# Folding the data-ready semaphores of the attention, similarity and MLP stages into the bank-free counters, with increments on the producing instructions

A Trainium2 kernel in raw Bass, reviewed for correctness before it was run.

## The reference

~~~python
import numpy as np
import jax
import jax.numpy as jnp
def _softmax(x, axis=-1):
    return jax.nn.softmax(x, axis=axis)
def _gelu(x):
    return jax.nn.gelu(x, approximate=True)
def _silu(x):
    return jax.nn.silu(x)
def _sigmoid(x):
    return jax.nn.sigmoid(x)
def _layernorm(x, axis=-1, eps=1e-05):
    m = jnp.mean(x, axis=axis, keepdims=True)
    v = jnp.var(x, axis=axis, keepdims=True)
    return (x - m) / jnp.sqrt(v + eps)
def _scatter_add(tgt, idx, src, axis=0):
    return tgt.at[idx].add(src)
def _segment_sum(src, seg, n):
    return jax.ops.segment_sum(src, seg, n)
kernel_name = 'mk_seq_preln_d1_jaxref_r4_5c32e5'
def setup_inputs(seed: int=0):
    np.random.seed(seed)
    _w = jnp.asarray
    def _L0_attn_setup():
        import jax, jax.numpy as jnp
        import numpy as np
        B, T, D, C = (4, 2048, 256, 64)
        key = jax.random.key(seed)
        k1, k2, k3 = jax.random.split(key, 3)
        out = jax.random.normal(k1, (B, T, D), jnp.float32)
        W_write = jax.random.normal(k2, (D, D), jnp.float32) / np.float32(np.sqrt(D))
        W_read = jax.random.normal(k3, (D, D), jnp.float32) / np.float32(np.sqrt(D))
        decay = jnp.float32(4.6)
        log_alpha = jnp.log(jnp.float32(0.03))
        return {'out': out, 'W_write': W_write, 'W_read': W_read, 'decay': decay, 'log_alpha': log_alpha}
    _L0_attn_in = _L0_attn_setup()
    def _L0_ffn_setup():
        import jax, jax.numpy as jnp
        import numpy as np
        HID = 256
        INTER = 1024
        RDIM = 128
        HEADS = 4
        NUM_EXPERTS = 4096
        NUM_KEYS = 128
        TOPK = 8
        B, T = (2, 512)
        key = jax.random.key(seed)
        ks = jax.random.split(key, 8)
        s = lambda fan_in: 1.0 / np.sqrt(fan_in)
        return {'hidden_states': jax.random.normal(ks[0], (B, T, HID), jnp.float32), 'Wq': jax.random.normal(ks[1], (HEADS * RDIM, HID), jnp.float32) * s(HID), 'keys': jax.random.normal(ks[2], (HEADS, NUM_KEYS, 2, RDIM // 2), jnp.float32) * s(RDIM // 2), 'down_embed': jax.random.normal(ks[3], (NUM_EXPERTS, HID), jnp.float32) * 0.02, 'up_embed': jax.random.normal(ks[4], (NUM_EXPERTS, HID), jnp.float32) * 0.02, 'Wg': jax.random.normal(ks[5], (INTER, HID), jnp.float32) * s(HID), 'Wu': jax.random.normal(ks[6], (INTER, HID), jnp.float32) * s(HID), 'Wd': jax.random.normal(ks[7], (HID, INTER), jnp.float32) * s(INTER)}
    _L0_ffn_in = _L0_ffn_setup()
    _d = {'L0_attn_out': _L0_attn_in['out'], 'L0_attn_W_write': _L0_attn_in['W_write'], 'L0_attn_W_read': _L0_attn_in['W_read'], 'L0_attn_decay': _L0_attn_in['decay'], 'L0_attn_log_alpha': _L0_attn_in['log_alpha'], 'L0_ffn_Wq': _L0_ffn_in['Wq'], 'L0_ffn_keys': _L0_ffn_in['keys'], 'L0_ffn_down_embed': _L0_ffn_in['down_embed'], 'L0_ffn_up_embed': _L0_ffn_in['up_embed'], 'L0_ffn_Wg': _L0_ffn_in['Wg'], 'L0_ffn_Wu': _L0_ffn_in['Wu'], 'L0_ffn_Wd': _L0_ffn_in['Wd']}
    _x0 = _d['L0_attn_out']
    _d['L0_attn_out'] = jax.random.normal(jax.random.fold_in(jax.random.key(seed), 1), (8, 512, 256), dtype=_x0.dtype)
    del _x0
    return _d
def reference(L0_attn_out, L0_attn_W_write, L0_attn_W_read, L0_attn_decay, L0_attn_log_alpha, L0_ffn_Wq, L0_ffn_keys, L0_ffn_down_embed, L0_ffn_up_embed, L0_ffn_Wg, L0_ffn_Wu, L0_ffn_Wd):
    def _L0_attn_ref(out, W_write, W_read, decay, log_alpha):
        import jax, jax.numpy as jnp
        import numpy as np
        B, T, D, C = (4, 2048, 256, 64)
        Bd, Td, Dd = out.shape
        nC = Td // C
        out32 = out.astype(jnp.float32)
        gamma = jax.nn.sigmoid(decay)
        log_gamma = jnp.log(gamma)
        v = out32 @ W_write.T
        wk = jnp.pad(out32[:, :-1], ((0, 0), (1, 0), (0, 0)))
        rk = out32
        p = jnp.arange(C)
        diffs = jnp.maximum(p[:, None] - 1 - p[None, :], 0)
        causal = (p[:, None] > p[None, :]).astype(jnp.float32)
        M = jnp.exp(diffs * log_gamma) * causal
        dec_inter = gamma ** p
        gw = gamma ** (C - 1 - p)
        gC = gamma ** C
        def chunk(x):
            return x.reshape(Bd, nC, C, Dd).transpose(1, 0, 2, 3)
        rk_c, wk_c, v_c = (chunk(rk), chunk(wk), chunk(v))
        def body(W, xs):
            r, w, vv = xs
            inter = jnp.einsum('bde,bce->bcd', W, r) * dec_inter[None, :, None]
            S = jnp.einsum('bcd,bed->bce', r, w)
            intra = jnp.einsum('bce,bed->bcd', S * M, vv)
            W_new = gC * W + jnp.einsum('bcd,bce->bde', vv * gw[None, :, None], w)
            return (W_new, inter + intra)
        W0 = jnp.zeros((Bd, Dd, Dd), jnp.float32)
        _, reads = jax.lax.scan(body, W0, (rk_c, wk_c, v_c))
        reads = reads.transpose(1, 0, 2, 3).reshape(Bd, Td, Dd)
        alpha = jnp.exp(log_alpha)
        return out + alpha * (reads @ W_read.T).astype(out.dtype)
    def _L0_ffn_ref(hidden_states, Wq, keys, down_embed, up_embed, Wg, Wu, Wd):
        import jax, jax.numpy as jnp
        import numpy as np
        HID = 256
        INTER = 1024
        RDIM = 128
        HEADS = 4
        NUM_EXPERTS = 4096
        NUM_KEYS = 128
        TOPK = 8
        B, T = (2, 512)
        b, t, _ = hidden_states.shape
        q = hidden_states @ Wq.T
        q = q.reshape(b, t, 2, HEADS, RDIM // 2)
        q = jnp.transpose(q, (2, 0, 1, 3, 4))
        sim = jnp.einsum('pbthn,hkpn->pbthk', q, keys)
        sx, ix = jax.lax.top_k(sim[0], TOPK)
        sy, iy = jax.lax.top_k(sim[1], TOPK)
        all_scores = (sx[..., :, None] + sy[..., None, :]).reshape(b, t, HEADS, TOPK * TOPK)
        all_indices = (ix[..., :, None] * NUM_KEYS + iy[..., None, :]).reshape(b, t, HEADS, TOPK * TOPK)
        scores, pk = jax.lax.top_k(all_scores, TOPK)
        indices = jnp.take_along_axis(all_indices, pk, axis=-1)
        down = down_embed[indices]
        up = up_embed[indices]
        w = jnp.einsum('btd,bthkd->bthk', hidden_states, down)
        w = jax.nn.silu(w) * jax.nn.softmax(scores, axis=-1)
        experts_states = jnp.einsum('bthk,bthkd->btd', w, up)
        mlp = jax.nn.silu(hidden_states @ Wg.T) * (hidden_states @ Wu.T) @ Wd.T
        return mlp + experts_states
    x = L0_attn_out
    x = x + _L0_attn_ref(_layernorm(x, axis=-1), L0_attn_W_write, L0_attn_W_read, L0_attn_decay, L0_attn_log_alpha)
    x = x + _L0_ffn_ref(_layernorm(x, axis=-1), L0_ffn_Wq, L0_ffn_keys, L0_ffn_down_embed, L0_ffn_up_embed, L0_ffn_Wg, L0_ffn_Wu, L0_ffn_Wd)
    return x
_drawn_inputs = setup_inputs
def setup_inputs(seed=0):
    import zlib
    import numpy as np
    out = dict(_drawn_inputs(seed))
    spreads = {}
    factors = {'L0_ffn_Wq': 8.0, 'L0_ffn_keys': 8.0, 'L0_ffn_down_embed': 8.0, 'L0_ffn_up_embed': 8.0}
    for name, (base, spread) in spreads.items():
        noise = np.random.default_rng([zlib.crc32(name.encode()), seed]).standard_normal(out[name].shape)
        drawn = base * np.exp(spread * noise) if base else spread * noise
        out[name] = jnp.asarray(drawn.astype(out[name].dtype))
    for name, factor in factors.items():
        out[name] = (out[name] * factor).astype(out[name].dtype)
    return out
~~~

## The kernel before

This version passed the check below.

Parts that the change does not touch are left out, as marked.

~~~python
from contextlib import ExitStack
import concourse.bass as bass
from concourse import mybir
ALU = mybir.AluOpType
ACT = mybir.ActivationFunctionType
F32, F16, I32, U32 = mybir.dt.float32, mybir.dt.float16, mybir.dt.int32, mybir.dt.uint32
AX_X = mybir.AxisListType.X
P = 128
NB, T, D = 8, 512, 256
NQ = T // P
KC = D // P
INTER, NIC = 1024, 1024 // P
HEADS, NK, TOPK, HALF = 4, 128, 8, 64
PAIRS = HEADS * TOPK
NE = 4096
NI = NE // P
TH = T // 2
TQ = TH // NQ
EPS = 1e-5
X_SCALE = 2.0 ** 10
W_SCALE = 2.0 ** 14
P_SCALE = 2.0 ** 12
RSQRT_SEED = 0x5F3759DF
EXPONENT = 0x7F800000
PIECE = 1024
NPIECE = 2 * KC * NE // PIECE
TABLE_AT = 8
RANKS_BEFORE = 6
MAX_SEQ = (1, 5)
SPLITS = {5: range(0, NPIECE // 2), 6: range(NPIECE // 2, NPIECE)}
LOOK = 2 * KC * NE // (MAX_SEQ[1] - MAX_SEQ[0])
HALVES = ((0, 0), (0, 1), (1, 0))
def dense_kernel(nc, x, wwrite, wreadT, decay, log_alpha, wq, keys, emb, wg, wu, wd,
                 ident_d, diffs_d, causal_d, iota_d, rank_d, qmask_d, x2_d, tab_d, x1_d, out):
    ctx = ExitStack()
    with ctx:
        ARENA = 36520
        X1_AT = NQ * D + KC * (T + 2) + NQ * D + NQ * T - P * 6 + T + KC * D
        SECOND = X1_AT + NQ * D + 16 * P + 2 * NI * TH + 5 * 4 * D
        arena = ctx.enter_context(nc.sbuf_tensor("arena", [P, ARENA], F32))
        embs = ctx.enter_context(nc.sbuf_tensor("embs", [P, 2 * KC * NE], F32))
        ident = ctx.enter_context(nc.sbuf_tensor("ident", [P, P], F32))
        iota = ctx.enter_context(nc.sbuf_tensor("iota", [P, P], F16))
        rank = ctx.enter_context(nc.sbuf_tensor("rank", [P, TOPK], F32))
        qmask = ctx.enter_context(nc.sbuf_tensor("qmask", [P, NQ], F32))
        scal = ctx.enter_context(nc.sbuf_tensor("scal", [P, 64], F32))
        bank = [ctx.enter_context(nc.psum_tensor(f"bank{i}", [P, 512], F32)) for i in range(8)]
        sems = {}
        def sem(name):
            if name not in sems:
                sems[name] = ctx.enter_context(nc.semaphore(name))
# ... lines 52 to 138 left out
        KF, WG, WU, WD_, DN, UP = range(6)
        mx, mxr, pw, rp, ws = (8 * n for n in range(5))
        SIM_OUT, GATE_IN, H_SCALE, MLP_OUT, Z_IN, PROB, EXP_OUT = range(40, 47)
        DEC, LA, NEG, POS, NAB, EXPN, LNN, LOGG, ALPHA = range(48, 57)
# ... lines 143 to 153 left out
        def _(sp):
            def load_x(b):
                sp.dma_start(xin, at(x_q, b).rearrange("o t q d -> (o t) q d")).then_inc(sem("x_in"), 16)
            load_x(0)
            for dst, src in ((ident[:, :], ident_d), (ww_sb, wwrite.rearrange("(k p) d -> p k d", p=P)),
# ... lines 159 to 165 left out
            sp.dma_start(raw_gu[:, KC * INTER:2 * KC * INTER], wu).then_inc(sem("mlp_in"), 16)
            sp.dma_start(raw_wd, wd).then_inc(sem("mlp_in"), 16)
            def prefetch(b):
                sp.wait_ge(sem("xin_used"), b + 1)
                load_x(b + 1)
            def store_x2(b):
                sp.wait_ge(sem("x2_lo"), 2 * b + 2)
                sp.dma_start(x2_d[bass.ds(b, 1)].rearrange("o p s k t -> (o p) s k t"), x2s).then_inc(sem("x2_out"), 16)
            def store_rows(b):
                sp.wait_ge(sem("x1m"), NQ * b + NQ)
                sp.dma_start(at(x1_q, b).rearrange("o t q d -> (o t) q d"), x1m).then_inc(sem("x1_out"), 16)
            def store_table(b):
                sp.wait_ge(sem("tab_ij"), b + 1)
                sp.wait_ge(sem("tab_lo"), b + 1)
                for h in range(2):
                    sp.dma_start(tab_d[bass.ds(b, 1), h].rearrange("o p n t -> (o p) n t"),
# ... lines 182 to 192 left out
            sp.wait_ge(sem("kf_lo"), 1)
            sp.wait_ge(sem("decay_tab"), 1)
            sp.wait_ge(sem("wc"), 1)
            for n in range(4):
                sp.dma_start(raw_emb[:, n * LOOK:(n + 1) * LOOK], emb[:, n * LOOK:(n + 1) * LOOK]).then_inc(sem("emb_in"), 16)
            sequence(0, first=True)
            with sp.Fori(1, NB - 2) as b:
                sequence(b)
            sequence(NB - 2, last=True)
            sp.wait_ge(sem("t2_full"), 2 * NB)
            sp.wait_ge(sem("x1"), 2 * NB)
            sp.wait_ge(sem("x2_out"), 16 * NB)
            sp.wait_ge(sem("tab_out"), 2 * 16 * (NB - 2))
            def load_tile(b, h):
                src = x2_d[bass.ds(b, 1)].rearrange("o p s k (q t) -> (o p) (s k q) t", q=NQ)[:, :, h * TQ:(h + 1) * TQ]
                sp.dma_start(x2_sb[:, h].rearrange("p s k (q t) -> p (s k q) t", q=NQ), src).then_inc(sem(f"x2_in{h}"), 16)
            def load_tab(b, h):
# ... lines 210 to 251 left out
        def _(pe):
# ... lines 253 to 264 left out
            def bank_free(n, b, k):
                pe.wait_ge(sem(f"att_free{n}"), 6 * b + k)
            def transpose_rows(src, b, k, ready, full):
                pe.wait_ge(sem(ready), b + 1)
                for kc in range(KC):
                    bank_free(kc, b, k)
                    for q in range(NQ):
                        last = pe.transpose(bank[kc][:, q * P:(q + 1) * P], src[:, q, kc * P:(kc + 1) * P], ident[:, :])
                    last.then_inc(sem(full), 1)
            def t1(b):
                transpose_rows(xhat, b, 0, "xhat", "t1_full")
            def values_scores(b):
                pe.wait_ge(sem("xT"), 2 * b + 2)
                pe.wait_ge(sem("wc"), 1)
                for n in range(2):
                    bank_free(n, b, 1)
                    for q in (2 * n, 2 * n + 1):
                        for k in range(KC):
                            last = pe.matmul(bank[n][:, (q % 2) * D:(q % 2 + 1) * D], xT[:, k, 1 + q * P:1 + (q + 1) * P],
                                             wc[:, k, :], start=(k == 0), stop=(k == KC - 1))
                    last.then_inc(sem("v_full"), 1)
                for s in range(NQ):
                    bank_free(s % 2, b, 2 + s // 2)
                    for k in range(KC):
                        last = pe.matmul(bank[s % 2][:, 0:T - P * s], xT[:, k, s * P:(s + 1) * P], xT[:, k, 1 + s * P:1 + T],
                                         start=(k == 0), stop=(k == KC - 1))
                    last.then_inc(sem("s_full"), 1)
            def reads(b):
                pe.wait_ge(sem("v"), 2 * b + 2)
                pe.wait_ge(sem("masked"), NQ * b + NQ)
                for n in range(2):
                    bank_free(n, b, 4)
                    for q in (2 * n, 2 * n + 1):
                        for s in range(q + 1):
                            last = pe.matmul(bank[n][:, (q % 2) * D:(q % 2 + 1) * D], att[s][:, (q - s) * P:(q - s + 1) * P],
                                             v_sb[:, s, :], start=(s == 0), stop=(s == q))
                    last.then_inc(sem("r_full"), 1)
            def t2(b):
                transpose_rows(x2n, b, 5, "x2n", "t2_full")
            def similarities(b):
                pe.wait_ge(sem("x2_lo"), 2 * b + 2)
                for q in range(NQ):
                    for n in range(2):
                        pe.wait_ge(sem(f"sim_free{n}"), (6 - n) * b + q)
                        last = three(bank[2 + n][:, :], lambda s, k: x2s[:, s, k, q * P:(q + 1) * P],
                                     lambda s, k: kf_s[:, s, k, n * 512:(n + 1) * 512])
                        last.then_inc(sem("sim_full"), 1)
# ... lines 312 to 320 left out
            def mlp_up(b, c):
                pe.wait_ge(sem(f"mlp_free{c % 2}"), 4 * b + c // 2)
                for g in range(2):
                    last = three(bank[4 + 2 * (c % 2) + g][:, :], lambda s, k: wgu_s[:, s, g, k, c * P:(c + 1) * P],
                                 lambda s, k: x2s[:, s, k])
                last.then_inc(sem("gu_full"), 1)
            def mlp_down(b):
                for n in range(2):
                    pe.wait_ge(sem(f"sim_free{n}"), (6 - n) * b + 5 - n)
                    for q in (2 * n, 2 * n + 1):
                        last = three(bank[2 + n][:, (q % 2) * D:(q % 2 + 1) * D],
                                     lambda s, k: h_s[:, s, k, q * P:(q + 1) * P],
                                     lambda s, k: wd_s[:, s, k, :], ks=NIC,
                                     each=(lambda k: pe.wait_ge(sem("h_lo"), NIC * b + k + 1)) if q == 0 else None)
                    last.then_inc(sem("down_full"), 1)
            def table_t(b, n, bank_sem, uses):
# ... lines 337 to 380 left out
            def sequence(b, first=False, last=False):
# ... lines 382 to 399 left out
                else:
                    for n in range(2):
                        pe.wait_ge(sem(f"att_free{n}"), 6 * NB)
                    for g in range(8):
                        scatter(0, 0, g)
# ... lines 405 to 422 left out
            for s in range(8, 16):
                scatter(0, 0, s)
            pe.wait_ge(sem("sim_free0"), 6 * NB)
            pe.wait_ge(sem("sim_free1"), 5 * NB)
            pe.wait_ge(sem("emb_lo"), NPIECE)
# ... lines 428 to 431 left out
            for n in range(2):
                pe.wait_ge(sem(f"mlp_free{n}"), 4 * NB)
            tile(0, 0, 2, table_at=TABLE_AT)
            tile(0, 1, 2)
# ... lines 436 to 441 left out
        def _(act):
            def copy(dst, src, scale=1.0):
                return act.activation(dst, src, ACT.Copy, scale=scale)
            act.wait_ge(sem("scal_chain"), 3)
# ... lines 446 to 450 left out
            act.wait_ge(sem("wc_full"), 1)
            copy(wc.rearrange("p k d -> p (k d)"), bank[0][:, :], col(ALPHA)).then_inc(sem("wc"), 1)
            act.wait_ge(sem("scal_chain"), 4)
            act.activation(decay_tab, diffs, ACT.Exp, scale=col(LOGG)).then_inc(sem("act_scal"), 1)
            def normalise(dst, src, b, ready, done):
                act.wait_ge(sem(ready), b + 1)
                act.wait_ge(sem("r_full"), 2 * b + (2 if done == "x2n" else 0))
                act.sem_inc(sem("act_steps"), 1)
                for q in range(NQ):
                    last = act.activation(dst[:, q], src[:, q], ACT.Identity, bias=r0[:, q:q + 1], scale=r2[:, q:q + 1])
                last.then_inc(sem(done), 1)
            def xT_out(b):
                for k in range(KC):
                    act.wait_ge(sem("t1_full"), 2 * b + k + 1)
                    copy(xT[:, k, 1:1 + T], bank[k][:, :]).then_inc(sem("xT"), 1)
                    act.wait_ge(sem("xT"), 2 * b + k + 1)
                    act.sem_inc(sem(f"att_free{k}"), 1)
            def v_out(b):
                for n in range(2):
                    act.wait_ge(sem("v_full"), 2 * b + n + 1)
                    copy(v_sb[:, 2 * n:2 * n + 2].rearrange("p q d -> p (q d)"), bank[n][:, :]).then_inc(sem("v"), 1)
                    act.wait_ge(sem("v"), 2 * b + n + 1)
                    act.sem_inc(sem(f"att_free{n}"), 1)
            def x2_hi(b):
                act.wait_ge(sem("x2_out"), 16 * b)
                for k in range(KC):
                    act.wait_ge(sem("t2_full"), 2 * b + k + 1)
                    act.activation(x2s[:, 0, k], bank[k][:, :], ACT.Copy, scale=X_SCALE).then_inc(sem("x2_hi"), 1)
            def sim_out(b, q):
                for n in range(2):
                    act.wait_ge(sem("sim_full"), 8 * b + 2 * q + n + 1)
                    if n == 0 and q == 0:
                        act.wait_ge(sem("topped"), NQ * b)
                    copy(sim[:, q, 4 * n:4 * n + 4].rearrange("p g k -> p (g k)"), bank[2 + n][:, :],
                         col(SIM_OUT)).then_inc(sem("sim"), 1)
                    act.wait_ge(sem("sim"), 8 * b + 2 * q + n + 1)
                    act.sem_inc(sem(f"sim_free{n}"), 1)
            def silu_gate(b, c):
                act.wait_ge(sem("gu_full"), NIC * b + c + 1)
                act.wait_ge(sem(f"mlp_free{c % 2}"), 4 * b + c // 2)
                act.activation(gate[:, c % 2], bank[4 + 2 * (c % 2)][:, :], ACT.Silu, scale=col(GATE_IN)).then_inc(sem("gate"), 1)
            def h_hi(b, c):
                act.wait_ge(sem("h32"), NIC * b + c + 1)
                act.wait_ge(sem("down_full"), 2 * b)
                copy(h_s[:, 0, c], h32[:, c % 2]).then_inc(sem("h_hi"), 1)
            def exp_scores(b):
                act.wait_ge(sem("esub"), b + 1)
                act.activation(esub, esub, ACT.Exp).then_inc(sem("exped"), 1)
            def tab_hi(b, n):
# ... lines 500 to 503 left out
                act.activation(tab16[:, 2], bank[n][:, 2 * P:3 * P].rearrange("p (h t) -> p h t", h=2),
                               ACT.Copy, scale=P_SCALE).then_inc(sem("tab_hi"), 1)
            normalise(xhat, xin, 0, "ln1", "xhat")
            act.wait_ge(sem("kf_full"), 1)
            for k in range(4):
                copy(kf32[:, k * 512:(k + 1) * 512], bank[4 + k][:, :]).then_inc(sem("kf32"), 1)
            xT_out(0)
            v_out(0)
            act.wait_ge(sem("w_scales"), 1)
            act.wait_ge(sem("kf32"), 4)
            kp, gp, up_, dp = weight_parts(0)
            copy(kp, kf32, col(ws + KF)).then_inc(sem("w_hi"), 1)
            copy(gp, raw_gu[:, 0:KC * INTER], col(ws + WG)).then_inc(sem("w_hi"), 1)
            copy(up_, raw_gu[:, KC * INTER:], col(ws + WU)).then_inc(sem("u_hi"), 1)
            act.wait_ge(sem("u_hi"), 1)
            copy(raw_gu[:, KC * INTER:], raw_gu[:, KC * INTER:], col(ws + WU)).then_inc(sem("u_hi"), 1)
            normalise(x2n, x1, 0, "ln2", "x2n")
            x2_hi(0)
            copy(dp, raw_wd, col(ws + WD_)).then_inc(sem("d_hi"), 1)
            act.wait_ge(sem("d_hi"), 1)
            copy(raw_wd, raw_wd, col(ws + WD_)).then_inc(sem("d_hi"), 1)
            def sequence(b, first=False, last=False):
                pieces = list(SPLITS.get(b, ())) if isinstance(b, int) else []
# ... lines 527 to 558 left out
            def emb_high(m):
                act.wait_ge(sem("e_scales"), 1)
                if m >= 2:
                    act.wait_ge(sem("emb_lo"), m - 1)
                copy(scaled[:, m % 2], raw_emb[:, m * PIECE:(m + 1) * PIECE], col(ws + (DN if m < NPIECE // 2 else UP))).then_inc(sem("scaled"), 1)
                act.wait_ge(sem("scaled"), m + 1)
                copy(parts[:, m, 0], scaled[:, m % 2]).then_inc(sem("emb_hi"), 1)
            def silu_of(b, h, s):
                act.wait_ge(sem("z"), 32 * b + 16 * h + s + 1)
                act.wait_ge(sem(f"s_free{s % 2}"), 16 * b + 8 * h + s // 2)
                act.activation(silu_z[:, s % 2], bank[2 + s % 2][:, :], ACT.Silu, scale=col(Z_IN)).then_inc(sem(f"z_free{s % 2}"), 1)
            def g_hi(b, h, s):
                act.wait_ge(sem(f"s_free{s % 2}"), 16 * b + 8 * h + s // 2 + 1)
                if not (isinstance(b, int) and b == h == s == 0):
                    act.wait_ge(sem("up"), 32 * b + 16 * h + s - 1)
                copy(g_s[:, s % 2, 0].rearrange("p i t -> p (i t)"), g32[:, s % 2]).then_inc(sem("g_hi"), 1)
            def p_out(b, h, s):
                act.wait_ge(sem("p_full"), 32 * b + 16 * h + s + 1)
# ... lines 577 to 597 left out
            for b in range(MAX_SEQ[1], NB):
                sequence(b, last=(b == NB - 1))
            act.wait_ge(sem("gu_full"), NIC * NB)
            act.wait_ge(sem("topped"), NQ * NB)
            for s in range(16):
                p_out(0, 0, s)
            act.wait_ge(sem("down_full"), 2 * NB)
            act.wait_ge(sem("x1m"), NQ * NB)
            act.wait_ge(sem("emb_lo"), NPIECE)
            silu_of(0, 0, 0)
            p_out(0, 1, 0)
            silu_of(0, 0, 1)
            p_out(0, 1, 1)
            g_hi(0, 0, 0)
# ... lines 612 to 619 left out
        def _(dve):
            def chained(name, base=0):
# ... lines 622 to 626 left out
                return link
            def split(dst, src, scale, hi):
                return dve.scalar_tensor_tensor(dst, src, scale, hi, ALU.mult, ALU.subtract)
            def step_past():
                dve.sem_inc(sem("dve_steps"), 1)
            def rsqrt(link, step_between=lambda: None):
                link(dve.tensor_scalar(ve, mv[:, :, 1], EPS, None, ALU.add))
                link(dve.tensor_scalar(nh, ve, -0.5, None, ALU.mult))
                link(dve.tensor_scalar(r0.bitcast(I32), ve.bitcast(I32), 1, None, ALU.arith_shift_right))
# ... lines 636 to 638 left out
                for _ in range(3):
                    link(dve.tensor_tensor(r0, r, r, ALU.mult))
                    link(dve.tensor_tensor(r0, r0, nh, ALU.mult))
                    o = r2 if r is r1 else r1
                    link(dve.scalar_tensor_tensor(o, r0, 1.5, r, ALU.add, ALU.mult))
                    r = o
                return r
# ... lines 646 to 653 left out
            def shift(r, done):
                dve.scalar_tensor_tensor(r0, mv[:, :, 0], -1.0, r, ALU.mult, ALU.mult).then_inc(sem(done), 1)
            LN_LINKS = 2 + 4 + 9
            def ln1(b):
                link = chained("ln1_chain", LN_LINKS * b)
                dve.wait_ge(sem("x_in"), 16 * b + 16)
                dve.wait_ge(sem("x2n"), b)
                moments(xin, link)
                shift(rsqrt(link), "ln1")
            def masks(b):
                dve.wait_ge(sem("r_full"), 2 * b)
                dve.wait_ge(sem("xsum"), b + 1)
                dve.wait_ge(sem("t1_full"), 2 * b + 2)
                for s in range(NQ):
                    dve.wait_ge(sem("s_full"), NQ * b + s + 1)
                    dve.tensor_tensor(att[s], bank[s % 2][:, 0:T - P * s], decay_tab[:, 0:T - P * s], ALU.mult).then_inc(sem("masked"), 1)
                    dve.wait_ge(sem("masked"), NQ * b + s + 1)
                    dve.sem_inc(sem(f"att_free{s % 2}"), 1)
            def add_reads(b):
                dve.wait_ge(sem("xsum"), b + 1)
                dve.wait_ge(sem("x2n"), b)
                dve.wait_ge(sem("x1_kept"), b)
                for n in range(2):
                    dve.wait_ge(sem("r_full"), 2 * b + n + 1)
                    dve.tensor_tensor(x1[:, 2 * n:2 * n + 2].rearrange("p q d -> p (q d)"), bank[n][:, :],
                                      xin[:, 2 * n:2 * n + 2].rearrange("p q d -> p (q d)"), ALU.add).then_inc(sem("x1"), 1)
                    dve.wait_ge(sem("x1"), 2 * b + n + 1)
                    dve.sem_inc(sem(f"att_free{n}"), 1)
                dve.sem_inc(sem("xin_used"), 1)
            def ln2(b, steps_between=(lambda: None, lambda: None)):
                link = chained("ln2_chain", LN_LINKS * b)
                dve.wait_ge(sem("xhat"), b + 1)
                moments(x1, link)
                steps_between[0]()
                shift(rsqrt(link, steps_between[1]), "ln2")
            def x2_lo(b):
                for k in range(KC):
                    dve.wait_ge(sem("x2_hi"), 2 * b + k + 1)
                    split(x2s[:, 1, k], bank[k][:, :], X_SCALE, x2s[:, 0, k]).then_inc(sem("x2_lo"), 1)
                    dve.wait_ge(sem("x2_lo"), 2 * b + k + 1)
                    dve.sem_inc(sem(f"att_free{k}"), 1)
            def top8_halves(b, q):
                if q == 0:
                    dve.wait_ge(sem("picks"), b)
                    dve.wait_ge(sem("hit"), 3 * b)
                    dve.wait_ge(sem("esub"), b)
                dve.wait_ge(sem("sim"), 8 * b + 2 * q + 2)
                step_past()
                for g in range(8):
                    last = dve.max(top[:, g // 4, q, g % 4], sim[:, q, g])
                last.then_inc(sem("top_chain"), 1)
                dve.wait_ge(sem("top_chain"), 5 * (NQ * b + q) + 1)
                dve.tensor_tensor(comb, top[:, 0, q, :, :].unsqueeze(3).to_broadcast([P, HEADS, 8, 8]),
                                  top[:, 1, q, :, :].unsqueeze(2).to_broadcast([P, HEADS, 8, 8]), ALU.add).then_inc(sem("top_chain"), 1)
            def top8_pairs(b, q):
                dve.wait_ge(sem("sim"), 8 * b + 2 * q + 2)
                step_past()
                for g in range(8):
                    last = dve.max_index(topi[:, g // 4, q, g % 4], top[:, g // 4, q, g % 4], sim[:, q, g])
                last.then_inc(sem("top_chain"), 1)
                dve.wait_ge(sem("top_chain"), 5 * (NQ * b + q) + 3)
                step_past()
                for h in range(HEADS):
                    last = dve.max(best[:, q, h], comb[:, h].rearrange("p a b -> p (a b)"))
                last.then_inc(sem("top_chain"), 1)
                dve.wait_ge(sem("top_chain"), 5 * (NQ * b + q) + 4)
                step_past()
                for h in range(HEADS):
                    last = dve.max_index(besti[:, (q * HEADS + h) * 8:(q * HEADS + h) * 8 + 8], best[:, q, h],
                                         comb[:, h].rearrange("p a b -> p (a b)"))
                last.then_inc(sem("top_chain"), 1)
                dve.wait_ge(sem("top_chain"), 5 * (NQ * b + q) + 5)
                dve.sem_inc(sem("topped"), 1)
            def top8(b, q):
                top8_halves(b, q)
                top8_pairs(b, q)
            def ranks(b):
                dve.wait_ge(sem("probs"), b)
                dve.wait_ge(sem("indices"), b)
                dve.tensor_scalar(rank_of[0], besti, 3, None, ALU.logical_shift_right)
                dve.tensor_scalar(rank_of[1], besti, 7, None, ALU.bitwise_and).then_inc(sem("ranks"), 1)
                dve.wait_ge(sem("ranks"), b + 1)
                for g in range(2):
                    dve.tensor_tensor(hit[g], rank_of[g].rearrange("p (g k) -> p g k", k=8).unsqueeze(3).to_broadcast([P, NQ * HEADS, 8, 8]),
# ... lines 738 to 743 left out
            def indices(b):
                dve.wait_ge(sem("picks"), b + 1)
                dve.wait_ge(sem("tab_full"), b)
                dve.wait_ge(sem("indices"), b)
                dve.tensor_scalar(past, pick[0], float(NI), float(P - 1), ALU.is_ge, ALU.mult).then_inc(sem("past"), 1)
                dve.tensor_scalar(table[:, 0], pick[0], float(NI - 1), None, ALU.min)
                dve.wait_ge(sem("past"), b + 1)
                dve.tensor_tensor(table[:, 1], pick[1], past, ALU.max).then_inc(sem("indices"), 1)
            def softmax(b):
# ... lines 753 to 755 left out
                e3 = esub.rearrange("p (g k) -> p g k", k=8)
                link(dve.tensor_reduce(esum, e3, AX_X, ALU.add))
                link(dve.reciprocal(esum, esum))
                dve.tensor_tensor(table[:, 2, :].rearrange("p (g k) -> p g k", k=8), e3,
                                  esum.unsqueeze(2).to_broadcast([P, NQ * HEADS, 8]), ALU.mult).then_inc(sem("probs"), 1)
            def hidden(b, c):
                dve.wait_ge(sem("gate"), NIC * b + c + 1)
                dve.wait_ge(sem("h_lo"), NIC * b + max(c - 1, 0))
                dve.scalar_tensor_tensor(h32[:, c % 2], bank[5 + 2 * (c % 2)][:, :], col(H_SCALE), gate[:, c % 2],
                                         ALU.mult, ALU.mult).then_inc(sem("h32"), 1)
                dve.wait_ge(sem("h32"), NIC * b + c + 1)
                dve.sem_inc(sem(f"mlp_free{c % 2}"), 1)
            def add_mlp(b, half):
                dve.wait_ge(sem("x1_out"), 16 * b)
                dve.wait_ge(sem("x1_kept"), b + 1)
                for q in (2 * half, 2 * half + 1):
                    dve.wait_ge(sem("down_full"), 2 * b + q // 2 + 1)
                    dve.scalar_tensor_tensor(x1m[:, q], bank[2 + q // 2][:, (q % 2) * D:(q % 2 + 1) * D], col(MLP_OUT),
                                             x1k[:, q], ALU.mult, ALU.add).then_inc(sem("x1m"), 1)
                    if q % 2:
                        dve.wait_ge(sem("x1m"), NQ * b + q + 1)
                        dve.sem_inc(sem(f"sim_free{q // 2}"), 1)
            def tab_lo(b, n):
                dve.wait_ge(sem("tab_hi"), b + 1)
                dve.wait_ge(sem("tab_ij"), b + 1)
                split(tab16[:, 3], bank[n][:, 2 * P:3 * P].rearrange("p (h t) -> p h t", h=2), P_SCALE,
                      tab16[:, 2]).then_inc(sem("tab_lo"), 1)
                dve.wait_ge(sem("tab_lo"), b + 1)
                if n == 2:
                    dve.sem_inc(sem("sim_free0"), 1)
            dve.wait_ge(sem("const_in"), 160)
            dve.tensor_scalar(col(NEG), col(DEC), -1.0, None, ALU.mult).then_inc(sem("scal_chain"), 1)
            dve.wait_ge(sem("scal_chain"), 1)
            dve.tensor_scalar(col(POS), col(NEG), 0.0, None, ALU.max).then_inc(sem("scal_chain"), 1)
            dve.tensor_tensor(col(NAB), col(NEG), col(DEC), ALU.min).then_inc(sem("scal_chain"), 1)
            dve.memset(xT[:, :, 0:1], 0.0).then_inc(sem("zero_col"), 1)
            ln1(0)
            dve.wait_ge(sem("act_scal"), 2)
            dve.wait_ge(sem("scal_chain"), 3)
            dve.scalar_tensor_tensor(col(LOGG), col(POS), -1.0, col(LNN), ALU.mult, ALU.subtract).then_inc(sem("scal_chain"), 1)
            dve.wait_ge(sem("act_scal"), 4)
            dve.tensor_tensor(decay_tab, decay_tab, causal, ALU.mult).then_inc(sem("decay_tab"), 1)
            dve.wait_ge(sem("decay_tab"), 1)
            dve.wait_ge(sem("zero_col"), 1)
            dve.wait_ge(sem("mlp_in"), 48)
# ... lines 801 to 820 left out
            dve.wait_ge(sem("w_hi"), 1)
            split(kl, kf32, col(ws + KF), kh).then_inc(sem("kf_lo"), 1)
            add_reads(0)
            ln2(0)
            x2_lo(0)
            dve.wait_ge(sem("w_hi"), 2)
            split(gl, raw_gu[:, 0:KC * INTER], col(ws + WG), gh).then_inc(sem("mlp_lo"), 1)
            dve.memset(col(mx + DN, 2), 0.0).then_inc(sem("mx_chain"), 1)
            def look(b, half):
                n = 2 * b - 1 + half
                dve.wait_ge(sem("emb_in"), 64)
# ... lines 832 to 837 left out
            def emb_scales():
# ... lines 839 to 841 left out
                link(dve.tensor_scalar(col(Z_IN), col(pw + DN), 1.0 / (X_SCALE * W_SCALE), None, ALU.mult))
                link(dve.tensor_scalar(col(PROB), col(rp + DN), 16 / P_SCALE, None, ALU.mult))
                link(dve.tensor_scalar(col(EXP_OUT), col(pw + DN), 1.0 / 16, None, ALU.mult))
                link(dve.scalar_tensor_tensor(col(EXP_OUT), col(EXP_OUT), 1.0 / W_SCALE, col(pw + UP), ALU.mult, ALU.mult))
                dve.sem_inc(sem("e_scales"), 1)
            def sequence(b, first=False):
                if not first:
# ... lines 849 to 855 left out
                top8_halves(b, 1)
                hidden(b, 0)
                hidden(b, 1)
                if first:
                    dve.wait_ge(sem("sim_free0"), NQ)
                    dve.sem_inc(sem("sim_free0"), 1)
                else:
                    tab_lo(b - 1, 2)
                top8_pairs(b, 1)
                masks(b + 1)
                top8(b, 2)
                hidden(b, 2)
                add_reads(b + 1)
                ln2(b + 1, (lambda: hidden(b, 3), lambda: hidden(b, 4)))
                if not isinstance(b, int):
                    look(b, 0)
                hidden(b, 5)
                top8_halves(b, 3)
                hidden(b, 6)
                hidden(b, 7)
                top8_pairs(b, 3)
                x2_lo(b + 1)
                ranks(b)
                add_mlp(b, 0)
# ... lines 880 to 882 left out
            def last_sequence(b):
# ... lines 884 to 886 left out
                top8_halves(b, 1)
                hidden(b, 0)
                top8_pairs(b, 1)
                hidden(b, 1)
                tab_lo(b - 1, 2)
                for q in (2, 3):
                    top8_halves(b, q)
                    hidden(b, 2 * q - 2)
                    top8_pairs(b, q)
                    hidden(b, 2 * q - 1)
                build_a(0, 0, 0, 0)
                build_a(0, 0, 0, 1)
                hidden(b, 6)
                build_a(0, 0, 0, 2)
                build_a(0, 0, 0, 3)
# ... lines 902 to 907 left out
            def product(b, h, s):
# ... lines 909 to 914 left out
                dve.tensor_tensor(g32[:, s % 2].rearrange("p (i q t) -> p i q t", i=2, q=NQ),
                                  silu_z[:, s % 2].rearrange("p (i q t) -> p i q t", i=2, q=NQ),
                                  p_sb[:, h, 2 * s:2 * s + 2], ALU.mult).then_inc(sem(f"s_free{s % 2}"), 1)
                if s == 15:
                    dve.wait_ge(sem("s_free1"), 16 * b + 8 * h + 8)
# ... lines 920 to 925 left out
            def build_a(b, h, c, step):
# ... lines 927 to 936 left out
                elif step == 1:
                    dve.wait_ge(sem("hit_i"), 8 * b + 4 * h + c + 1)
                    dve.wait_ge(sem("a_built"), 8 * b + 4 * h + c)
                    for m in range(2):
                        dve.tensor_tensor(hit_p[:, m], hit_i, tab[:, 2 + m, t0:t0 + 16].unsqueeze(2).to_broadcast([P, 16, NI]),
                                          ALU.mult).then_inc(sem("hit_p"), 1)
                else:
                    m = step - 2
# ... lines 945 to 953 left out
            def finish(b, h):
# ... lines 955 to 957 left out
                for u in range(2):
                    dve.scalar_tensor_tensor(fin[:, h, u], bank[4 + 2 * h + u][:, 0:D], col(EXP_OUT), res[:, h, u],
                                             ALU.mult, ALU.add).then_inc(sem("fin"), 1)
                dve.wait_ge(sem("fin"), 4 * b + 2 * h + 2)
                dve.sem_inc(sem(f"sum_free{h}"), 2)
# ... lines 963 to 997 left out
            for m in range(12, 22):
                build_a(0, m // 16, m % 16 // 4, m % 4)
            dve.wait_ge(sem("h_lo"), NIC * NB)
            dve.wait_ge(sem("down_full"), 2 * NB)
            dve.wait_ge(sem("emb_lo"), NPIECE)
# ... lines 1003 to 1014 left out
        def _(pool):
            MAX = bass.bass_isa.ReduceOp.max
            pool.wait_ge(sem("xhat"), 1)
            pool.tensor_tensor(xin, xin, xhat, ALU.add).then_inc(sem("xsum"), 1)
            pool.wait_ge(sem("w_max"), 4)
            pool.partition_all_reduce(col(mxr, 4), col(mx, 4), P, MAX).then_inc(sem("w_maxed"), 1)
# ... lines 1021 to 1024 left out
            pool.wait_ge(sem("d_hi"), 2)
            pool.tensor_tensor(dl, raw_wd, dh, ALU.subtract).then_inc(sem("mlp_lo"), 1)
            def residual(b):
                pool.wait_ge(sem("xhat"), b + 1)
                pool.tensor_tensor(xin, xin, xhat, ALU.add).then_inc(sem("xsum"), 1)
            def keep(b):
                pool.wait_ge(sem("x1"), 2 * b + 2)
                pool.wait_ge(sem("x1m"), NQ * b)
                pool.sem_inc(sem("pool_steps"), 1)
                pool.tensor_copy(x1k, x1).then_inc(sem("x1_kept"), 1)
            def h_lo(b, c):
                pool.wait_ge(sem("h_hi"), NIC * b + c + 1)
                pool.tensor_tensor(h_s[:, 1, c], h32[:, c % 2], h_s[:, 0, c], ALU.subtract).then_inc(sem("h_lo"), 1)
            def select(b, g):
                if g == 0:
# ... lines 1040 to 1042 left out
                def link(ins):
                    n[0] += 1
                    ins.then_inc(sem("sel_chain"), 1)
                    pool.wait_ge(sem("sel_chain"), SEL * b + n[0])
                link(pool.tensor_tensor(hit2, hit[g], topf[:, g].unsqueeze(2).to_broadcast([P, NQ * HEADS, 8, 8]), ALU.mult))
                link(pool.tensor_tensor(hit[g][:, :, :, 0:4], hit2[:, :, :, 0:4], hit2[:, :, :, 4:8], ALU.add))
                link(pool.tensor_tensor(hit2[:, :, :, 0:2], hit[g][:, :, :, 0:2], hit[g][:, :, :, 2:4], ALU.add))
                link(pool.tensor_tensor(pick[g].rearrange("p (g k) -> p g k", k=8), hit2[:, :, :, 0], hit2[:, :, :, 1], ALU.add))
                if g == 1:
                    pool.sem_inc(sem("picks"), 1)
            SEL = 8
            def emb_low(m):
# ... lines 1055 to 1101 left out
def kernel(L0_attn_out, L0_attn_W_write, L0_attn_W_read, L0_attn_decay, L0_attn_log_alpha, L0_ffn_Wq,
# ... lines 1103 to 1134 left out
    for name, arr in ins:
        arrays[f"in_{name}"] = arr
        args.append(nc.dram_tensor(f"in_{name}", arr.shape, mb.dt.from_np(arr.dtype), kind="ExternalInput").ap())
    args.append(nc.dram_tensor("x2_parts", [NB, P, 2, KC, T], F16, kind="Internal").ap())
    args.append(nc.dram_tensor("pick_tables", [NB, 2, P, 4, TQ], F16, kind="Internal").ap())
    args.append(nc.dram_tensor("x1_rows", [NB, T, D], F32, kind="Internal").ap())
    args.append(nc.dram_tensor("out_0", [NB, T, D], F32, kind="ExternalOutput").ap())
# ... lines 1142 to 1145 left out
~~~

## The change

The PSUM evacuations touched here used to raise their own semaphore, wait for it on the same engine, and then raise a bank-free counter with a separate `sem_inc`. The change puts the bank-free increment on the evacuating instruction and makes consumers wait for a named position in that counter (`ROWS`, `SCORES`, `READS`, `ROWS2`), so `xT`, `v`, `masked`, `x1`, `x2_lo`, `sim`, `h32` and `x1m` are dropped. The top-8 chain goes from five links to four because its last group raises `topped` itself. This removes self-waits and sequencer instructions from the ACT and DVE streams, and `hidden(b, 5)` moves ahead of `look(b, 0)`.

~~~diff
--- before.py
+++ after.py
@@ -19,8 +19,9 @@
 EPS = 1e-5
 X_SCALE = 2.0 ** 10
 W_SCALE = 2.0 ** 14
 P_SCALE = 2.0 ** 12
+ROWS, SCORES, READS, ROWS2 = 1, 4, 5, 6
 RSQRT_SEED = 0x5F3759DF
 EXPONENT = 0x7F800000
 PIECE = 1024
 NPIECE = 2 * KC * NE // PIECE
@@ -168,12 +169,14 @@
             def prefetch(b):
                 sp.wait_ge(sem("xin_used"), b + 1)
                 load_x(b + 1)
             def store_x2(b):
-                sp.wait_ge(sem("x2_lo"), 2 * b + 2)
+                for n in range(2):
+                    sp.wait_ge(sem(f"att_free{n}"), 6 * b + ROWS2)
                 sp.dma_start(x2_d[bass.ds(b, 1)].rearrange("o p s k t -> (o p) s k t"), x2s).then_inc(sem("x2_out"), 16)
             def store_rows(b):
-                sp.wait_ge(sem("x1m"), NQ * b + NQ)
+                sp.wait_ge(sem("sim_free0"), 6 * b + 6)
+                sp.wait_ge(sem("sim_free1"), 5 * b + 5)
                 sp.dma_start(at(x1_q, b).rearrange("o t q d -> (o t) q d"), x1m).then_inc(sem("x1_out"), 16)
             def store_table(b):
                 sp.wait_ge(sem("tab_ij"), b + 1)
                 sp.wait_ge(sem("tab_lo"), b + 1)
@@ -199,9 +202,10 @@
             with sp.Fori(1, NB - 2) as b:
                 sequence(b)
             sequence(NB - 2, last=True)
             sp.wait_ge(sem("t2_full"), 2 * NB)
-            sp.wait_ge(sem("x1"), 2 * NB)
+            for n in range(2):
+                sp.wait_ge(sem(f"att_free{n}"), 6 * NB)
             sp.wait_ge(sem("x2_out"), 16 * NB)
             sp.wait_ge(sem("tab_out"), 2 * 16 * (NB - 2))
             def load_tile(b, h):
                 src = x2_d[bass.ds(b, 1)].rearrange("o p s k (q t) -> (o p) (s k q) t", q=NQ)[:, :, h * TQ:(h + 1) * TQ]
@@ -273,9 +277,10 @@
                     last.then_inc(sem(full), 1)
             def t1(b):
                 transpose_rows(xhat, b, 0, "xhat", "t1_full")
             def values_scores(b):
-                pe.wait_ge(sem("xT"), 2 * b + 2)
+                for n in range(2):
+                    pe.wait_ge(sem(f"att_free{n}"), 6 * b + ROWS)
                 pe.wait_ge(sem("wc"), 1)
                 for n in range(2):
                     bank_free(n, b, 1)
                     for q in (2 * n, 2 * n + 1):
@@ -289,10 +294,10 @@
                         last = pe.matmul(bank[s % 2][:, 0:T - P * s], xT[:, k, s * P:(s + 1) * P], xT[:, k, 1 + s * P:1 + T],
                                          start=(k == 0), stop=(k == KC - 1))
                     last.then_inc(sem("s_full"), 1)
             def reads(b):
-                pe.wait_ge(sem("v"), 2 * b + 2)
-                pe.wait_ge(sem("masked"), NQ * b + NQ)
+                for n in range(2):
+                    pe.wait_ge(sem(f"att_free{n}"), 6 * b + SCORES)
                 for n in range(2):
                     bank_free(n, b, 4)
                     for q in (2 * n, 2 * n + 1):
                         for s in range(q + 1):
@@ -301,9 +306,10 @@
                     last.then_inc(sem("r_full"), 1)
             def t2(b):
                 transpose_rows(x2n, b, 5, "x2n", "t2_full")
             def similarities(b):
-                pe.wait_ge(sem("x2_lo"), 2 * b + 2)
+                for n in range(2):
+                    pe.wait_ge(sem(f"att_free{n}"), 6 * b + ROWS2)
                 for q in range(NQ):
                     for n in range(2):
                         pe.wait_ge(sem(f"sim_free{n}"), (6 - n) * b + q)
                         last = three(bank[2 + n][:, :], lambda s, k: x2s[:, s, k, q * P:(q + 1) * P],
@@ -461,17 +467,13 @@
                 last.then_inc(sem(done), 1)
             def xT_out(b):
                 for k in range(KC):
                     act.wait_ge(sem("t1_full"), 2 * b + k + 1)
-                    copy(xT[:, k, 1:1 + T], bank[k][:, :]).then_inc(sem("xT"), 1)
-                    act.wait_ge(sem("xT"), 2 * b + k + 1)
-                    act.sem_inc(sem(f"att_free{k}"), 1)
+                    copy(xT[:, k, 1:1 + T], bank[k][:, :]).then_inc(sem(f"att_free{k}"), 1)
             def v_out(b):
                 for n in range(2):
                     act.wait_ge(sem("v_full"), 2 * b + n + 1)
-                    copy(v_sb[:, 2 * n:2 * n + 2].rearrange("p q d -> p (q d)"), bank[n][:, :]).then_inc(sem("v"), 1)
-                    act.wait_ge(sem("v"), 2 * b + n + 1)
-                    act.sem_inc(sem(f"att_free{n}"), 1)
+                    copy(v_sb[:, 2 * n:2 * n + 2].rearrange("p q d -> p (q d)"), bank[n][:, :]).then_inc(sem(f"att_free{n}"), 1)
             def x2_hi(b):
                 act.wait_ge(sem("x2_out"), 16 * b)
                 for k in range(KC):
                     act.wait_ge(sem("t2_full"), 2 * b + k + 1)
@@ -481,17 +483,15 @@
                     act.wait_ge(sem("sim_full"), 8 * b + 2 * q + n + 1)
                     if n == 0 and q == 0:
                         act.wait_ge(sem("topped"), NQ * b)
                     copy(sim[:, q, 4 * n:4 * n + 4].rearrange("p g k -> p (g k)"), bank[2 + n][:, :],
-                         col(SIM_OUT)).then_inc(sem("sim"), 1)
-                    act.wait_ge(sem("sim"), 8 * b + 2 * q + n + 1)
-                    act.sem_inc(sem(f"sim_free{n}"), 1)
+                         col(SIM_OUT)).then_inc(sem(f"sim_free{n}"), 1)
             def silu_gate(b, c):
                 act.wait_ge(sem("gu_full"), NIC * b + c + 1)
                 act.wait_ge(sem(f"mlp_free{c % 2}"), 4 * b + c // 2)
                 act.activation(gate[:, c % 2], bank[4 + 2 * (c % 2)][:, :], ACT.Silu, scale=col(GATE_IN)).then_inc(sem("gate"), 1)
             def h_hi(b, c):
-                act.wait_ge(sem("h32"), NIC * b + c + 1)
+                act.wait_ge(sem(f"mlp_free{c % 2}"), 4 * b + c // 2 + 1)
                 act.wait_ge(sem("down_full"), 2 * b)
                 copy(h_s[:, 0, c], h32[:, c % 2]).then_inc(sem("h_hi"), 1)
             def exp_scores(b):
                 act.wait_ge(sem("esub"), b + 1)
@@ -601,9 +601,10 @@
             act.wait_ge(sem("topped"), NQ * NB)
             for s in range(16):
                 p_out(0, 0, s)
             act.wait_ge(sem("down_full"), 2 * NB)
-            act.wait_ge(sem("x1m"), NQ * NB)
+            act.wait_ge(sem("sim_free0"), 6 * NB)
+            act.wait_ge(sem("sim_free1"), 5 * NB)
             act.wait_ge(sem("emb_lo"), NPIECE)
             silu_of(0, 0, 0)
             p_out(0, 1, 0)
             silu_of(0, 0, 1)
@@ -665,21 +666,19 @@
                 dve.wait_ge(sem("xsum"), b + 1)
                 dve.wait_ge(sem("t1_full"), 2 * b + 2)
                 for s in range(NQ):
                     dve.wait_ge(sem("s_full"), NQ * b + s + 1)
-                    dve.tensor_tensor(att[s], bank[s % 2][:, 0:T - P * s], decay_tab[:, 0:T - P * s], ALU.mult).then_inc(sem("masked"), 1)
-                    dve.wait_ge(sem("masked"), NQ * b + s + 1)
-                    dve.sem_inc(sem(f"att_free{s % 2}"), 1)
+                    dve.tensor_tensor(att[s], bank[s % 2][:, 0:T - P * s], decay_tab[:, 0:T - P * s], ALU.mult).then_inc(sem(f"att_free{s % 2}"), 1)
             def add_reads(b):
                 dve.wait_ge(sem("xsum"), b + 1)
                 dve.wait_ge(sem("x2n"), b)
                 dve.wait_ge(sem("x1_kept"), b)
                 for n in range(2):
                     dve.wait_ge(sem("r_full"), 2 * b + n + 1)
                     dve.tensor_tensor(x1[:, 2 * n:2 * n + 2].rearrange("p q d -> p (q d)"), bank[n][:, :],
-                                      xin[:, 2 * n:2 * n + 2].rearrange("p q d -> p (q d)"), ALU.add).then_inc(sem("x1"), 1)
-                    dve.wait_ge(sem("x1"), 2 * b + n + 1)
-                    dve.sem_inc(sem(f"att_free{n}"), 1)
+                                      xin[:, 2 * n:2 * n + 2].rearrange("p q d -> p (q d)"), ALU.add).then_inc(sem(f"att_free{n}"), 1)
+                for n in range(2):
+                    dve.wait_ge(sem(f"att_free{n}"), 6 * b + READS)
                 dve.sem_inc(sem("xin_used"), 1)
             def ln2(b, steps_between=(lambda: None, lambda: None)):
                 link = chained("ln2_chain", LN_LINKS * b)
                 dve.wait_ge(sem("xhat"), b + 1)
@@ -688,47 +687,46 @@
                 shift(rsqrt(link, steps_between[1]), "ln2")
             def x2_lo(b):
                 for k in range(KC):
                     dve.wait_ge(sem("x2_hi"), 2 * b + k + 1)
-                    split(x2s[:, 1, k], bank[k][:, :], X_SCALE, x2s[:, 0, k]).then_inc(sem("x2_lo"), 1)
-                    dve.wait_ge(sem("x2_lo"), 2 * b + k + 1)
-                    dve.sem_inc(sem(f"att_free{k}"), 1)
+                    split(x2s[:, 1, k], bank[k][:, :], X_SCALE, x2s[:, 0, k]).then_inc(sem(f"att_free{k}"), 1)
             def top8_halves(b, q):
                 if q == 0:
                     dve.wait_ge(sem("picks"), b)
                     dve.wait_ge(sem("hit"), 3 * b)
                     dve.wait_ge(sem("esub"), b)
-                dve.wait_ge(sem("sim"), 8 * b + 2 * q + 2)
+                for n in range(2):
+                    dve.wait_ge(sem(f"sim_free{n}"), (6 - n) * b + q + 1)
                 step_past()
                 for g in range(8):
                     last = dve.max(top[:, g // 4, q, g % 4], sim[:, q, g])
                 last.then_inc(sem("top_chain"), 1)
-                dve.wait_ge(sem("top_chain"), 5 * (NQ * b + q) + 1)
+                dve.wait_ge(sem("top_chain"), 4 * (NQ * b + q) + 1)
                 dve.tensor_tensor(comb, top[:, 0, q, :, :].unsqueeze(3).to_broadcast([P, HEADS, 8, 8]),
                                   top[:, 1, q, :, :].unsqueeze(2).to_broadcast([P, HEADS, 8, 8]), ALU.add).then_inc(sem("top_chain"), 1)
             def top8_pairs(b, q):
-                dve.wait_ge(sem("sim"), 8 * b + 2 * q + 2)
+                for n in range(2):
+                    dve.wait_ge(sem(f"sim_free{n}"), (6 - n) * b + q + 1)
                 step_past()
                 for g in range(8):
                     last = dve.max_index(topi[:, g // 4, q, g % 4], top[:, g // 4, q, g % 4], sim[:, q, g])
                 last.then_inc(sem("top_chain"), 1)
-                dve.wait_ge(sem("top_chain"), 5 * (NQ * b + q) + 3)
+                dve.wait_ge(sem("top_chain"), 4 * (NQ * b + q) + 2)
                 step_past()
                 for h in range(HEADS):
                     last = dve.max(best[:, q, h], comb[:, h].rearrange("p a b -> p (a b)"))
                 last.then_inc(sem("top_chain"), 1)
-                dve.wait_ge(sem("top_chain"), 5 * (NQ * b + q) + 4)
+                dve.wait_ge(sem("top_chain"), 4 * (NQ * b + q) + 4)
                 step_past()
                 for h in range(HEADS):
                     last = dve.max_index(besti[:, (q * HEADS + h) * 8:(q * HEADS + h) * 8 + 8], best[:, q, h],
                                          comb[:, h].rearrange("p a b -> p (a b)"))
-                last.then_inc(sem("top_chain"), 1)
-                dve.wait_ge(sem("top_chain"), 5 * (NQ * b + q) + 5)
-                dve.sem_inc(sem("topped"), 1)
+                last.then_inc(sem("topped"), 1)
             def top8(b, q):
                 top8_halves(b, q)
                 top8_pairs(b, q)
             def ranks(b):
+                dve.wait_ge(sem("topped"), NQ * b + NQ)
                 dve.wait_ge(sem("probs"), b)
                 dve.wait_ge(sem("indices"), b)
                 dve.tensor_scalar(rank_of[0], besti, 3, None, ALU.logical_shift_right)
                 dve.tensor_scalar(rank_of[1], besti, 7, None, ALU.bitwise_and).then_inc(sem("ranks"), 1)
@@ -761,21 +759,17 @@
             def hidden(b, c):
                 dve.wait_ge(sem("gate"), NIC * b + c + 1)
                 dve.wait_ge(sem("h_lo"), NIC * b + max(c - 1, 0))
                 dve.scalar_tensor_tensor(h32[:, c % 2], bank[5 + 2 * (c % 2)][:, :], col(H_SCALE), gate[:, c % 2],
-                                         ALU.mult, ALU.mult).then_inc(sem("h32"), 1)
-                dve.wait_ge(sem("h32"), NIC * b + c + 1)
-                dve.sem_inc(sem(f"mlp_free{c % 2}"), 1)
+                                         ALU.mult, ALU.mult).then_inc(sem(f"mlp_free{c % 2}"), 1)
             def add_mlp(b, half):
                 dve.wait_ge(sem("x1_out"), 16 * b)
                 dve.wait_ge(sem("x1_kept"), b + 1)
                 for q in (2 * half, 2 * half + 1):
                     dve.wait_ge(sem("down_full"), 2 * b + q // 2 + 1)
-                    dve.scalar_tensor_tensor(x1m[:, q], bank[2 + q // 2][:, (q % 2) * D:(q % 2 + 1) * D], col(MLP_OUT),
-                                             x1k[:, q], ALU.mult, ALU.add).then_inc(sem("x1m"), 1)
-                    if q % 2:
-                        dve.wait_ge(sem("x1m"), NQ * b + q + 1)
-                        dve.sem_inc(sem(f"sim_free{q // 2}"), 1)
+                    last = dve.scalar_tensor_tensor(x1m[:, q], bank[2 + q // 2][:, (q % 2) * D:(q % 2 + 1) * D], col(MLP_OUT),
+                                                    x1k[:, q], ALU.mult, ALU.add)
+                last.then_inc(sem(f"sim_free{half}"), 1)
             def tab_lo(b, n):
                 dve.wait_ge(sem("tab_hi"), b + 1)
                 dve.wait_ge(sem("tab_ij"), b + 1)
                 split(tab16[:, 3], bank[n][:, 2 * P:3 * P].rearrange("p (h t) -> p h t", h=2), P_SCALE,
@@ -866,11 +860,11 @@
                 top8(b, 2)
                 hidden(b, 2)
                 add_reads(b + 1)
                 ln2(b + 1, (lambda: hidden(b, 3), lambda: hidden(b, 4)))
+                hidden(b, 5)
                 if not isinstance(b, int):
                     look(b, 0)
-                hidden(b, 5)
                 top8_halves(b, 3)
                 hidden(b, 6)
                 hidden(b, 7)
                 top8_pairs(b, 3)
@@ -1027,10 +1021,12 @@
             def residual(b):
                 pool.wait_ge(sem("xhat"), b + 1)
                 pool.tensor_tensor(xin, xin, xhat, ALU.add).then_inc(sem("xsum"), 1)
             def keep(b):
-                pool.wait_ge(sem("x1"), 2 * b + 2)
-                pool.wait_ge(sem("x1m"), NQ * b)
+                for n in range(2):
+                    pool.wait_ge(sem(f"att_free{n}"), 6 * b + READS)
+                pool.wait_ge(sem("sim_free0"), 6 * b)
+                pool.wait_ge(sem("sim_free1"), 5 * b)
                 pool.sem_inc(sem("pool_steps"), 1)
                 pool.tensor_copy(x1k, x1).then_inc(sem("x1_kept"), 1)
             def h_lo(b, c):
                 pool.wait_ge(sem("h_hi"), NIC * b + c + 1)
~~~

## The check

The check is the build for the chip, then a run in the instruction-level simulator with its race detector on. The run must end, and the outputs must be finite and agree with the reference within bounds. The ways it can end:

A. it passes
B. a data race: two accesses to the same memory (SBUF, PSUM or DRAM) that nothing orders, a PSUM bank conflict among them
C. a semaphore race: a wait that different increments can meet, or an increment or clear that is not ordered with a wait and can change what the wait sees
D. deadlock or hang: instructions wait on each other for ever, whether the build finds the cycle, the simulator stops, or the run times out
E. NaN or inf turns up in an output or on the way
F. wrong values: finite, but they differ from the reference by more than the check allows
G. a read of memory that was never written or still holds another tile's data, or an access out of bounds
H. the build refuses the kernel: no space, an operand or instruction that the hardware rules do not allow, or a check of the builder such as low-precision accumulation
I. the chip stops the program with an error

## The review, before the run

**`att_free{n}`.** Per batch each bank gets `xT_out` (1), `v_out` (2), two of the four `masks` (3, 4), `add_reads` (5) and `x2_lo` (6). That is six, matching `6 * b`.
- ACT and DVE both raise it, so order matters. PE serialises them: it waits `bank_free(n, b, 1)` before values, `2 + s // 2` before scores, 4 before reads, 5 before `t2` and `6 * (b + 1)` before the next `t1`. No increment can overtake another, so each threshold names one event.
- `SCORES` = 4 on both banks covers both halves of `v_sb` and all four `att[s]`.
- `ROWS2` = 6 covers both `k` of `x2s`. The high halves are included because DVE waited `x2_hi`.

**`sim_free0`/`sim_free1`.**
- Bank 2 gets four `sim_out`, one table slot and one `add_mlp(b, 0)`, six in all. Bank 3 gets four and one, five in all.
- `top8_*` waits `(6 - n) * b + q + 1`, at most `6b + 4`.
- For that to mean sims only, the table increment must come after the fourth sim. In the first batch this is explicit: `dve.wait_ge(sem("sim_free0"), NQ)`. Later, `table_t` refills bank 2, `similarities` takes slots 0 to 3, and `mlp_down` waits `6b + 5`, so the table holds slot 5.
- `store_rows` at `6b + 6` and `5b + 5`, and `keep` at `6b` and `5b`, therefore mean `add_mlp` of b and of b-1. The next sims cannot mask this, since PE waits `6(b + 1)` first.
- In `add_mlp` the increment sits on the odd q. DVE order covers the even one.

**`mlp_free`.** Only `hidden` raises it, four times per parity per batch. `h_hi` waits `4b + c // 2 + 1`, which is exactly `hidden(b, c)`. Pool's read of `h32` follows through `h_hi`. Reuse of an `h32` slot is still held by `h_lo`.

**`top_chain`.** The four links are max, comb, max_index and best.
- best needs comb, and waits +2. besti needs best, and waits +4. Position 4 also implies that `topi` is done.
- `comb` of q+1 overwrites what besti of q reads. It waits `4 * (…) + 1`, raised by a max group issued after that besti, so the read has finished.
- `besti` is next read in `ranks`, which gains `wait_ge(sem("topped"), NQ * b + NQ)`. The Trainium skill's VectorE page says program order alone does not make a same-engine read after a write safe, so this line is needed, and it is there.
- ACT overwrites `sim` after `topped`, which follows both readers.

**Other removed self-waits on DVE.**
- `x1` is read by `ln2` on DVE. `add_reads` keeps a wait on both banks at `READS`, which also guards `xin_used`.
- `att`, `x2s`, `h32` and `x1m` are not read back by DVE. Their next writes come after `r_full`, `x2_hi`, `h_lo` and `x1_out`, each of which follows from the earlier write.

**ACT.** `xT`, `v_sb` and `sim` are consumed only by other engines, and ACT's next writes to them come behind `t1_full`, `r_full` and `topped`, so completion increments suffice.

**PSUM.** Every release that the change moves now fires when the evacuating instruction completes, so PE cannot write a bank still being read. The PSUM page of the Trainium skill asks for the increment on the engine instruction, and this does that.

**Deadlock.** Each new wait marks the same event as the old one, or one that engine order already places earlier. The final `att_free` wait of `6 * NB` needs `x2_lo(NB - 1)`, issued in sequence NB-2. Moving `hidden(b, 5)` gives the order that integer-b sequences already had.

**Numerics.** No operand, scale or shape changes.

**Least trust.** Two places depend on text left out. A leftover wait on a retired semaphore would hang. In `last_sequence`, `build_a` runs after `top8_pairs(b, 3)` without a wait on that last group. It would matter only if its buffers alias `comb`, `best` or `besti`; the last two are still needed by `ranks`, so aliasing looks unlikely.

A 0.79, B 0.08, C 0.04, D 0.05, E 0.005, F 0.02, G 0.005, H 0.01, I 0.00

Forecast: A

## The result

The version passed the check.

## Which parts matter

Each of these was run through the same check:

- the change without its part at lines 293 to 473 (from `pe.wait_ge(sem("v"), 2 * b + 2)`) of the kernel before: deadlocked ("DeadlockException: Deadlock detected! / simulate(): machine quiescent with 8 timeline(s) still parked — deadlock: /   core 0 I-398: parked on SemWait { wait: SyncWait { sync_type: semaphore, id: 141, ant_name: Some("masked"), wait_mode: sem_ge_imm, wait_value: Some(4), wait_reg: None }, receive_overhead_ns: 12 }")
- the change without its part at lines 485 to 671 (from `col(SIM_OUT)).then_inc(sem("sim"), 1)`) of the kernel before: deadlocked ("DeadlockException: Deadlock detected! / simulate(): machine quiescent with 49 timeline(s) still parked — deadlock: /   core 0 I-5125: parked on SemWait { wait: SyncWait { sync_type: semaphore, id: 173, ant_name: Some("h32"), wait_mode: sem_ge_imm, wait_value: Some(1), wait_reg: None }, receive_overhead_ns: 4 }")
- the change without its part at lines 731 to 1032 (from `dve.wait_ge(sem("probs"), b)`) of the kernel before: deadlocked ("DeadlockException: Deadlock detected! / simulate(): machine quiescent with 40 timeline(s) still parked — deadlock: /   core 0 I-5116: parked on SemWait { wait: SyncWait { sync_type: semaphore, id: 144, ant_name: Some("gu_full"), wait_mode: sem_ge_imm, wait_value: Some(3), wait_reg: None }, receive_overhead_ns: 4 }")

## Why

The rewrite holds because each surviving counter has a fixed order of raises within a batch. Each new threshold therefore names one finished instruction.

**`att_free{n}`.** Each bank gets six raises per batch: `xT_out`, `v_out`, two `masks`, `add_reads` and `x2_lo`. ACT and DVE both raise it, but PE fills a bank again only behind `pe.wait_ge(sem(f"att_free{n}"), 6 * b + k)`, with k equal to 0 in `t1`, then 1, then 2 and 3, then 4, then 5. An ACT raise and a DVE raise of one bank cannot change places.

The loop over both banks in `reads` waits for the last mask of each bank directly. At q = 1 the first bank's product reads `att[1]`, which was evacuated from bank 1. With bank 0 alone, that read would rest on DVE order, since bank 0's second mask is issued after the one that writes `att[1]` (not run).

**`sim_free0`.** This counter mixes four sims, one table slot and one `add_mlp` per batch. `top8_halves(b, 2)` waits for `6b + 3`. A table raise after only two sims would meet that wait before `sim[:, 2]` was written. In the first batch `dve.wait_ge(sem("sim_free0"), NQ)` prevents it. In later batches the order rests on `table_t`, whose body is left out; no reported race contradicts it.

**`mlp_free`.** In the printed code only `hidden` raises it. `4 * b + c // 2 + 1` is the raise of `hidden(b, c)`, because parity c % 2 has had c // 2 raises before it in the batch.

**Same-engine reads on DVE.** `ln2` reads `x1`. The new loop waiting for `6 * b + READS` stands after both adds and before the separate `xin_used` increment. `besti` is read by `ranks`, which now waits `sem("topped"), NQ * b + NQ`. `best` and `topi` are complete at chain position 4, for which `top8_pairs` waits. In the printed `sequence`, dropping the `READS` loop or the `topped` wait would leave a same-engine read behind program order only (not run).

**Runs with a part left out.** All three deadlocked, and the new parts depend on one another.
- First run: PE `reads` keeps its wait on `masked`, while `masks` on DVE raises only `att_free`. The printed value 4 is `NQ * b + NQ` at b = 0. No later instruction raises `masked`.
- Second run: ACT `h_hi` keeps its wait on `h32`, while `hidden` on DVE raises only `mlp_free`. The printed value 1 is b = 0, c = 0.
- Third run: Pool's `keep` goes back to waiting on `x1`, which `add_reads` on DVE no longer raises. The printed waiter is on `gu_full` at 3, which fits ACT's `silu_gate(0, 2)`. `x1` is the retired semaphore that this revert waits for with no raiser left (`h32` and `x1m` come back with theirs), but the chain from `keep` to `gu_full` runs through engine sequences left out, so that link is inferred.

**What stays open.** The three runs show that producers and consumers had to change together. They do not test a wrong threshold. The third run also dropped the `topped` wait in `ranks`, but it deadlocked, so it does not show whether that wait is needed. No run isolates the move of `hidden(b, 5)`.

## On a chip

The pass says nothing about the time saved by the removed self-waits. Some reuse, such as the next `comb` write after the `besti` group, rests on a later DVE instruction's increment implying that the earlier ones have finished. The Trainium skill's PSUM page calls the VectorE queue strict FIFO, but no chip run is shown.

## The review in hindsight

The forecast was right. The deciding step was counting the six raises of `att_free` and finding that "PE serialises them", so two engines could share one counter. The warning that "A leftover wait on a retired semaphore would hang" describes what the first two left-out runs showed directly.

One step was weaker than it read. For later batches the review says "`similarities` takes slots 0 to 3, and `mlp_down` waits `6b + 5`, so the table holds slot 5." The wait in `mlp_down` proves that five raises happened, not that the table's came fifth. That order depends on the body of `table_t`, which is left out, and the place belonged in the least-trust list.

"Each new wait marks the same event as the old one, or one that engine order already places earlier" covers the wait before `best`, which moved from the third link, `max_index`, to the second, `comb`; the `top_chain` paragraph justifies that earlier point. It does not cover SP's final wait, which moved from `add_reads` to the later `x2_lo`. The review takes that one up in its next sentence.

## What to carry to other kernels

When a data-ready semaphore is folded into a buffer-free counter, list every raiser of the counter in one trip and find what keeps those raises in order, such as a wait or, between increments on one engine's compute instructions, that engine's own order. Then a threshold below the trip's total names one event. Search every engine for waits on the retired name, since one left behind with a count above zero and no raiser parks its engine for ever, as two of the runs show directly. When a same-engine self-wait is removed, check whether that engine reads the result later, because program order alone does not make the read safe.
